# A change to a kernel

A Trainium2 kernel in Tile for eight cores. Each change is traced through the code before it is run; then its result is given, and at the end why.

## The inputs

From the reference program:

~~~python
kernel_name = 'mk_sandwich_d1_jaxref_r8_494994'
~~~

The reference program's inputs, by name, type and shape, before any split over the cores:

~~~text
L0_attn_x: bfloat16 [4, 1024, 128]
L0_attn_w_down_q: bfloat16 [64, 128]
L0_attn_w_down_kv: bfloat16 [64, 128]
L0_attn_w_up_q: bfloat16 [1024, 64]
L0_attn_w_up_k: bfloat16 [1024, 64]
L0_attn_w_up_v: bfloat16 [1024, 64]
L0_attn_w_out: bfloat16 [128, 1024]
L0_attn_ln_scale: bfloat16 [128]
L0_attn_ln_bias: bfloat16 [128]
L0_ffn_router_kernel_DE: bfloat16 [128, 8]
L0_ffn_kernel_gating_EDF: bfloat16 [8, 128, 256]
L0_ffn_kernel_up_EDF: bfloat16 [8, 128, 256]
L0_ffn_kernel_down_EFD: bfloat16 [8, 256, 128]
~~~

## The kernel

This version passes the check below.

~~~python
import numpy as np
from concourse import bass, mybir
dt = mybir.dt
F16, BF, F32 = dt.float16, dt.bfloat16, dt.float32
ACT = mybir.ActivationFunctionType
ALU = mybir.AluOpType
PSUM = bass.MemoryType.PSUM
EPS = 1e-5
NJ = 4
OWN_POS = [0, 1, 6, 7]
PAR_POS = [2, 3, 4, 5]
MAKE_Y = {19: 0, 29: 1, 40: 2, 44: 3}
SEGS = [(256, 256), (0, 128), (128, 128), (512, 256), (768, 256)]
def input_shard_spec():
    return {"L0_attn_x": (("core_a", "core_b"), None, None)}
def _tables():
    inv = 1.0 / 10000.0 ** (np.arange(0, 64, 2, dtype=np.float32) / 64)
    fr = np.outer(np.arange(1024, dtype=np.float32), inv)
    cos = np.concatenate([np.cos(fr), np.cos(fr)], -1)[:, ::2].T
    sin = np.concatenate([np.sin(fr), np.sin(fr)], -1)[:, ::2].T
    C = np.concatenate([cos, cos, cos, cos], 0)
    S = np.concatenate([-sin, sin, -sin, sin], 0)
    tab = np.stack([C, S], 1)
    rope = np.zeros((2, 128, 2, 1024), np.float32)
    for half in range(2):
        for t in range(4):
            own = half * 512 + 4 * np.arange(128) + t
            par = (1 - half) * 512 + 4 * np.arange(128) + t
            rope[half, :, :, OWN_POS[t] * 128 : OWN_POS[t] * 128 + 128] = tab[:, :, own]
            rope[half, :, :, PAR_POS[t] * 128 : PAR_POS[t] * 128 + 128] = tab[:, :, par]
    perm = np.zeros((128, 256), np.float32)
    for h in range(2):
        for i in range(32):
            for two in range(2):
                row = h * 64 + 2 * i + two
                perm[row, h * 64 + two * 32 + i] = 1
                perm[row, 128 + h * 64 + (1 - two) * 32 + i] = 1
    cst = np.concatenate([np.eye(128, dtype=np.float32), perm], 1)
    return rope.astype(np.float16), cst.astype(np.float16)
def kernel(tc, ins, outs):
    nc = tc.nc
    pre = "L0_attn_"
    out = outs[0]
    rope_np, cst_np = _tables()
    rope_d = nc.inline_tensor(rope_np, name="rope_tab")
    cst_d = nc.inline_tensor(cst_np, name="cst_tab")
    x_d = ins[pre + "x"]
    import contextlib
    st = contextlib.ExitStack()
    with st:
        cp = st.enter_context(tc.tile_pool(name="const", bufs=1))
        wp = st.enter_context(tc.tile_pool(name="work", bufs=4))
        pS = st.enter_context(tc.tile_pool(name="pS", bufs=2, space=PSUM))
        pO = st.enter_context(tc.tile_pool(name="pO", bufs=1, space=PSUM))
        pM = st.enter_context(tc.tile_pool(name="pM", bufs=2, space=PSUM))
        pY = st.enter_context(tc.tile_pool(name="pY", bufs=1, space=PSUM))
        snd = [cp.tile([128, 2, 128], F16, name=f"snd{k}") for k in range(2)]
        rcv = [cp.tile([128, 8, 256], F16, name=f"rcv{k}") for k in range(2)]
        mine = cp.tile([128, 4, 128], BF, name="mine")
        PIECES = [(0, 1), (1, 1), (2, 1), (3, 1)]
        STORES = [(0, 1), (1, 1), (2, 2)]
        every_t = [cp.tile([128, 8, n * 128], BF, name=f"every{t}") for t, n in STORES]
        okm = cp.tile([1, 8], F32, name="okm")
        oks = cp.tile([1, 8, 8], F32, name="oks")
        every = [every_t[0][:], every_t[1][:], every_t[2][:, :, 0:128], every_t[2][:, :, 128:256]]
        main = st.enter_context(contextlib.ExitStack())
        cc = main.enter_context(
            tc.collective(
                replica_groups=[list(range(8))],
                shared_outs=[r[:] for r in rcv] + [e[:] for e in every_t] + [oks[:]],
                sems=7,
            )
        )
        main.enter_context(tc.manual_schedule())
        def mm(o, l, r, start=True, stop=True, **kw):
            return nc.tensor.matmul(o, l, r, start=start, stop=stop, **kw)
        def bank(tag="m", dtype=F32):
            if tag == "m":
                return pM.tile([128, 512 if dtype == F32 else 1024], dtype, name="bm", tag="m")
            return {"Y": Y, "pt": Y[:, 256:512].bitcast(F16), "ptb": Y[:, 256:512].bitcast(BF), "ao": Y[:, 128:256], "py": Y[:, 0:128]}[tag]
        Y = pY.tile([128, 512], F32, name="Y")
        held = set()
        def lock(name):
            while name in held:
                yield "hop"
            held.add(name)
        wz = cp.tile([128, 512], F16, name="wz")
        nc.vector.memset(wz[:], 0.0)
        pid = nc.sync.partition_id()
        half = nc.sync.snap(pid & 1)
        ppid = nc.gpsimd.partition_id()
        ph = nc.gpsimd.snap(1 - (ppid & 1))
        pr = nc.s_assert_within(ppid >> 1, 0, 3)
        x_sb = cp.tile([128, 8, 128], BF, name="x_sb")
        cst = cp.tile([128, 384], F16, name="cst")
        rope = cp.tile([128, 2, 1024], F16, name="rope")
        xo = x_d[0, bass.ds(half * 512, 512), :].rearrange("(p t) d -> p t d", t=4)
        xp = x_d[0, bass.ds((1 - half) * 512, 512), :].rearrange("(p t) d -> p t d", t=4)
        nc.sync.dma_start(out=x_sb[:, 0:2, :], in_=xo[:, 0:2, :])
        nc.sync.dma_start(out=x_sb[:, 2:4, :], in_=xp[:, 0:2, :])
        epsh = cp.tile([128, 1], F32, name="epsh")
        nc.vector.memset(epsh[:], float(EPS * EPS / (1.0 + EPS)))
        dummy = cp.tile([128, 1], F32, name="dummy")
        wdn = cp.tile([128, 128], BF, name="wdn")
        nc.scalar.dma_start(out=cst[:], in_=cst_d[:, :])
        nc.scalar.dma_start(out=wdn[0:64, :], in_=ins[pre + "w_down_q"][:, :])
        nc.scalar.dma_start(out=wdn[64:128, :], in_=ins[pre + "w_down_kv"][:, :])
        nc.scalar.activation(dummy[:], epsh[:], ACT.Sqrt)
        sbr = cp.tile([1, 2, 128], BF, name="sbr")
        nc.gpsimd.dma_start(out=sbr[:, 0, :], in_=ins[pre + "ln_scale"][:].unsqueeze(0))
        nc.gpsimd.dma_start(out=sbr[:, 1, :], in_=ins[pre + "ln_bias"][:].unsqueeze(0))
        wqk = cp.tile([128, 4, 128], BF, name="wqk")
        nc.sync.dma_start(out=x_sb[:, 4:6, :], in_=xp[:, 2:4, :])
        nc.sync.dma_start(out=x_sb[:, 6:8, :], in_=xo[:, 2:4, :])
        nc.sync.dma_start(out=wqk[:, :, 0:64], in_=ins[pre + "w_up_q"][bass.ds(half * 512, 512), :].rearrange("(t p) c -> p t c", p=128))
        nc.sync.dma_start(out=wqk[:, :, 64:128], in_=ins[pre + "w_up_k"][bass.ds(half * 512, 512), :].rearrange("(t p) c -> p t c", p=128))
        for a in range(2):
            nc.sync.dma_start(
                out=rope[:, :, 512 * a : 512 * a + 512],
                in_=rope_d[bass.ds(half, 1), :, :, 512 * a : 512 * a + 512].rearrange("o p a b -> p (o a) b"),
            )
        one = cp.tile([1, 1], BF, name="one")
        nc.vector.memset(one[:], 1.0)
        cka = cp.tile([128, 8, 65], F16, name="cka")
        ident = cst[:, 0:128]
        perm = cst[:, 128:384]
        identb = cp.tile([128, 128], BF, name="identb")
        nhalf = cp.tile([128, 4], F32, name="nhalf")
        wv = cp.tile([128, 4, 128], BF, name="wv")
        wT = [cp.tile([128, 4, 256], BF, name=f"wT{s}") for s in range(2)]
        kT = [cp.tile([128, 1024], F16, name=f"kT{j}") for j in range(NJ)]
        qT = [cp.tile([128, 4, 2, 256], F16, name=f"qT{j}") for j in range(NJ)]
        nc.vector.memset(wT[0][64:128], 0.0)
        nc.vector.memset(wT[1][0:64], 0.0)
        nc.gpsimd.memset(nhalf[:], -0.5)
        ones = cp.tile([128, 1], F16, name="ones")
        nc.gpsimd.memset(ones[:], 1.0)
        nc.gpsimd.memset(cka[:, :, 64:65], 1.0)
        def zero(j, e):
            e.memset(qT[j][64:128, :, 0, :], 0.0)
            e.memset(qT[j][0:64, :, 1, :], 0.0)
        zero(0, nc.vector)
        zero(1, nc.gpsimd)
        wdT = cp.tile([128, 128], F16, name="wdT")
        sbf = cp.tile([128, 2], F32, name="sbf")
        bet = cp.tile([128, 1], F32, name="bet")
        wdTu = cp.tile([128, 128], BF, name="wdTu")
        sb2 = cp.tile([128, 2], BF, name="sb2")
        wps = {}
        warm_t = pS.tile([128, 1024], F32, name="S")
        def warm(n):
            for k in range(n):
                mm(warm_t[:, 512 * (k % 2) : 512 * (k % 2) + 512], wz[:, 0:128], wz[:])
        def down_weight():
            ps = wps["d"] = bank("m")
            mm(ps[:, 0:128], wdn[:], ident)
            warm(4)
            for k in range(2):
                mm(ps[:, 384 + k : 385 + k], sbr[:, k, :], one[:])
            nc.scalar.copy(wdTu[:], ps[:, 0:128])
            nc.vector.tensor_copy(sbf[:], ps[:, 384:386])
            nc.vector.tensor_scalar(wdT[:], ps[:, 0:128], sbf[:, 0:1], float((1.0 + EPS) ** -0.5), ALU.mult, ALU.mult)
            nc.vector.tensor_copy(sb2[:], ps[:, 384:386])
        def down_bias():
            mm(wps["d"][:, 256:257], wdTu[:], sb2[:, 1:2])
        def up_mm(j2):
            ps = wps[j2] = bank("m")
            for k in range(2):
                mm(ps[:, k * 256 : k * 256 + 256], wqk[:, 2 * j2 + k, :], perm)
        def up_copy(j2, s):
            r = slice(64 * s, 64 * s + 64)
            nc.scalar.copy(wT[s][r, 2 * j2 : 2 * j2 + 2, :].rearrange("p a b -> p (a b)"), wps[j2][r, :])
        bsx = cp.tile([128, 8, 6], F32, name="bsx")
        mvx = cp.tile([128, 8, 2], F32, name="mvx")
        rh = cp.tile([128, 8], F32, name="rh")
        ry = cp.tile([128, 8], F32, name="ry")
        nbx = cp.tile([128, 4], F32, name="nbx")
        xn = cp.tile([128, 8, 128], F16, name="xn")
        xnT = cp.tile([128, 1024], F16, name="xnT")
        cT = cp.tile([128, 1024], F16, name="cT")
        def g_stats(g, mid=None):
            for i in range(4 * g, 4 * g + 4):
                nc.vector.bn_stats(bsx[:, i, :], x_sb[:, i, :])
                if i == 5:
                    nc.vector.tensor_copy(bet[:], wps["d"][:, 256:257])
            for i in range(4 * g, 4 * g + 4):
                nc.vector.bn_aggr(mvx[:, i, :], bsx[:, i, :])
            if mid:
                mid()
            s = slice(4 * g, 4 * g + 4)
            nc.scalar.activation(rh[:, s], mvx[:, s, 1], ACT.Sqrt, bias=epsh[:, 0:1])
            nc.vector.reciprocal(rh[:, s], rh[:, s])
            if g == 1:
                nc.vector.scalar_tensor_tensor(nbx[:], mvx[:, 4:8, 0], -1.0, rh[:, 4:8], ALU.mult, ALU.mult)
        def g_norm(g):
            for i in range(4 * g, 4 * g + 4):
                if g == 1:
                    nc.scalar.activation(xn[:, i, :], x_sb[:, i, :], ACT.Identity, bias=nbx[:, i - 4 : i - 3], scale=rh[:, i : i + 1])
                    continue
                nc.vector.tensor_scalar(xn[:, i, :], x_sb[:, i, :], mvx[:, i, 0:1], rh[:, i : i + 1], ALU.subtract, ALU.mult)
        def g_trans(g):
            pt = bank("pt")
            for i in range(4 * g, 4 * g + 4):
                nc.tensor.transpose(pt[:, (i % 4) * 128 : (i % 4) * 128 + 128], xn[:, i, :], ident)
            if g == 0:
                nc.scalar.copy(xnT[:, 0:512], pt)
            else:
                nc.vector.tensor_copy(xnT[:, 512:1024], pt)
        def g_lat(g):
            sl = slice(512 * g, 512 * g + 512)
            pc = bank("m")
            mm(pc[:], wdT[:], xnT[:, sl])
            if g == 0:
                nc.scalar.activation(cT[:, sl], pc[:], ACT.Identity, bias=bet[:, 0:1])
            else:
                for h in range(2):
                    c = slice(256 * h, 256 * h + 256)
                    nc.vector.tensor_scalar(cT[:, 512 + 256 * h : 768 + 256 * h], pc[:, c], bet[:, 0:1], None, ALU.add)
        def g_cka(g):
            pt = bank("pt")
            for i in range(4):
                c0 = 512 * g + i * 128
                nc.tensor.transpose(pt[:, i * 128 : i * 128 + 128], cT[:, c0 : c0 + 128], ident)
            nc.vector.tensor_copy(cka[:, 4 * g : 4 * g + 4, 0:64], pt[:, 0:512].rearrange("p (t c) -> p t c", t=4)[:, :, 64:128])
        ntag = [0]
        def unit(j, isk, u, eng=None, tags=("m", "m", "Y"), mid=None):
            isk = int(isk)
            cs = slice(256 * u, 256 * u + 256)
            p = bank(tags[ntag[0] % len(tags)])
            ntag[0] += 1
            for s in range(2):
                mm(p[:, 256 * s : 256 * s + 256], wT[isk][:, j, 128 * s : 128 * s + 128], cT[:, cs])
            if mid:
                mid()
            t = wp.tile([128, 2, 256], F16, name="rp", bufs=8)
            nc.vector.tensor_mul(t[:], p[:].rearrange("p (s c) -> p s c", s=2), rope[:, :, cs])
            e = eng or nc.gpsimd
            e2 = eng or (nc.vector if len(tags) > 1 else nc.gpsimd)
            if isk:
                e.tensor_add(kT[j][:, cs], t[:, 0, :], t[:, 1, :])
            else:
                for h in range(2):
                    r = slice(64 * h, 64 * h + 64)
                    (e, e2)[h].tensor_add(qT[j][r, u, h, :], t[r, 0, :], t[r, 1, :])
        rl_all = cp.tile([128, 8, 8], F32, name="rl_all")
        blocks = []
        for si, (q0, C) in enumerate(SEGS):
            for j in range(NJ):
                nb = 4 if C == 256 else 2
                for b in range(nb):
                    blocks.append((si, q0, C, j, b, nb))
        Sb, Pb, Ob, Onb = {}, {}, {}, {}
        def QK(i):
            if i >= len(blocks):
                return
            si, q0, C, j, b, nb = blocks[i]
            S = Sb[i] = pS.tile([128, 1024], F32, name="S")
            nk = 512 // C
            u, o = q0 // 256, q0 % 256
            for kk in range(nk):
                kt = b * nk + kk
                mm(S[:, kk * 2 * C : kk * 2 * C + 2 * C], kT[j][:, kt * 128 : kt * 128 + 128], qT[j][:, u, :, o : o + C])
        def EXP(i):
            P = Pb[i] = wp.tile([128, 1024], BF, name="P", bufs=6)
            nc.scalar.activation(P[:], Sb.pop(i)[:], ACT.Exp, scale=0.125)
        def PV(i):
            si, q0, C, j, b, nb = blocks[i]
            nk, nq = 512 // C, C // 128
            P = Pb.pop(i)
            if b == 0:
                Ob[0] = pO.tile([128, 512], F32, name="O")
            Ov = Ob[0][:, 0 : 2 * nq * 66].rearrange("p (h t c) -> p h t c", h=2, t=nq)
            for kk in range(nk):
                kt = b * nk + kk
                for h in range(2):
                    for t in range(nq):
                        mm(
                            Ov[:, h, t, 0:65],
                            P[:, (2 * kk + h) * C + t * 128 : (2 * kk + h) * C + t * 128 + 128],
                            cka[:, kt, :],
                            start=(kt == 0 and h == 0 and t == 0),
                            stop=(kt == 7 and h == 1 and t == nq - 1),
                            skip_group_check=True,
                        )
            if b == nb - 1:
                if j == 0:
                    Onb[si] = wp.tile([128, nq, 512], F16, name="On", bufs=3)
                On = Onb[si]
                t0 = q0 // 128
                rl = rl_all[:, t0 : t0 + nq, 2 * j : 2 * j + 2].rearrange("p t h -> p h t")
                nc.vector.reciprocal(rl, Ov[:, :, :, 64])
                nc.vector.tensor_tensor(
                    On[:, :, j * 128 : j * 128 + 128].rearrange("p t (h c) -> p h t c", h=2),
                    Ov[:, :, :, 0:64],
                    rl.unsqueeze(3).to_broadcast([128, 2, nq, 64]),
                    ALU.mult,
                )
        wo = cp.tile([128, 512], BF, name="wo")
        M = cp.tile([128, 4, 128], F16, name="M")
        wr = cp.tile([128, 8], BF, name="wr")
        wg = cp.tile([128, 8, 256], BF, name="wg")
        wu = cp.tile([128, 8, 256], BF, name="wu")
        wdw = cp.tile([128, 8, 2, 128], BF, name="wdw")
        def late_loads():
            nc.vector.tensor_copy(wo[0:1, 0:1], cT[0:1, 1023:1024])
            nc.sync.dma_start(out=wo[:], in_=ins[pre + "w_out"][:, bass.ds(half * 512, 512)])
            wv_d = ins[pre + "w_up_v"][bass.ds(half * 512, 512), :].rearrange("(t h p) c -> h p t c", h=2, p=64)
            nc.sync.dma_start(out=wv[0:64, :, 0:64], in_=wv_d[0])
            nc.sync.dma_start(out=wv[64:128, :, 64:128], in_=wv_d[1])
            nc.sync.dma_start(out=wr[:], in_=ins["L0_ffn_router_kernel_DE"][:, :])
            nc.sync.dma_start(out=wg[:], in_=ins["L0_ffn_kernel_gating_EDF"][:, :, :].rearrange("e d f -> d e f"))
            nc.sync.dma_start(out=wu[:], in_=ins["L0_ffn_kernel_up_EDF"][:, :, :].rearrange("e d f -> d e f"))
            nc.sync.dma_start(out=wdw[:], in_=ins["L0_ffn_kernel_down_EFD"][:, :, :].rearrange("e (a p) d -> p e a d", p=128))
        y_sb = cp.tile([128, 4, 128], F32, name="y_sb")
        H = "hop"
        def build_M():
            woT = cp.tile([128, 4, 128], BF, name="woT")
            yield from lock("Y")
            for k in range(4):
                nc.tensor.transpose(bank("ptb")[:, k * 128 : k * 128 + 128], wo[:, k * 128 : k * 128 + 128], identb[:])
            yield H
            nc.vector.tensor_copy(woT[:].rearrange("p a b -> p (a b)"), bank("ptb"))
            yield H
            held.discard("Y")
            ps = bank("m")
            for k in range(4):
                mm(ps[:, k * 128 : k * 128 + 128], wv[:, k, :], woT[:, k, :])
            nc.vector.tensor_copy(M[:].rearrange("p a b -> p (a b)"), ps[:])
        xc = cp.tile([128, 2, 128], F32, name="xc")
        vx2 = cp.tile([128, 2], F32, name="vx2")
        x1m = cp.tile([128, 2, 128], F32, name="x1m")
        def make_xc():
            for t in range(2):
                i = OWN_POS[2 + t]
                nc.gpsimd.tensor_scalar(xc[:, t, :], x_sb[:, i, :], mvx[:, i, 0:1], None, ALU.subtract)
            nc.gpsimd.tensor_scalar(vx2[:], mvx[:, 6:8, 1], 1.0 + EPS, None, ALU.add)
        def make_y(ts):
            for t in ts:
                i = OWN_POS[t]
                nc.gpsimd.tensor_scalar(ry[:, t : t + 1], mvx[:, i, 1:2], EPS, None, ALU.add)
                nc.gpsimd.tensor_tensor(ry[:, t : t + 1], ry[:, t : t + 1], nhalf[:, 0:1], ALU.pow)
                nc.gpsimd.tensor_scalar(y_sb[:, t, :], x_sb[:, i, :], mvx[:, i, 0:1], ry[:, t : t + 1], ALU.subtract, ALU.mult)
        def late_units():
            for j in range(NJ):
                yield from lock("Y")
                unit(j, False, 3, tags=("Y",))
                yield H
                held.discard("Y")
        def out_proj(On, t, mid=None):
            yield H
            yield from lock("Y")
            pt = bank("pt")
            for j in range(NJ):
                nc.tensor.transpose(pt[:, j * 128 : j * 128 + 128], On[:, t, j * 128 : j * 128 + 128], ident)
            yield H
            OnT = wp.tile([128, 4, 128], F16, name="OnT")
            nc.vector.tensor_copy(OnT[:].rearrange("p a b -> p (a b)"), pt[:])
            if mid:
                mid()
            yield H
            yield H
            ao_ps = bank("ao")
            for j in range(NJ):
                mm(ao_ps[:, 0:128], OnT[:, j, :], M[:, j, :], start=(j == 0), stop=(j == NJ - 1))
            yield H
        sent = set()
        def send_partial(On, k):
            yield H
            yield from lock("Y")
            pt = Y[:].bitcast(F16)
            for t in range(2):
                for j in range(NJ):
                    nc.tensor.transpose(pt[:, (4 * t + j) * 128 : (4 * t + j) * 128 + 128], On[:, t, j * 128 : j * 128 + 128], ident)
            yield H
            OnT = wp.tile([128, 8, 128], F16, name="OnT2", bufs=1)
            nc.vector.tensor_copy(OnT[:].rearrange("p a b -> p (a b)"), pt)
            yield H
            yield H
            for t in range(2):
                for j in range(NJ):
                    mm(Y[:, t * 128 : t * 128 + 128], OnT[:, 4 * t + j, :], M[:, j, :], start=(j == 0), stop=(j == NJ - 1))
            yield H
            nc.vector.tensor_copy(snd[k][:].rearrange("p t d -> p (t d)"), Y[:, 0:256])
            held.discard("Y")
            yield H
            sent.add(k)
            inc = cc.remote_dma_broadcast_einops(rcv[k][:], snd[k][:].rearrange("p t d -> p (t d)"), remote_sem=cc.sems[k], repeat="R p f -> S p R f")
            cc.wait_inc(cc.sems[k], inc, acquire=[rcv[k][:]])
        def add_partial(yr, t, n):
            r = rcv[t // 2][:].rearrange("p (a b) f -> p a b f", b=2)
            c = (t % 2) * 128
            rv = r[:, bass.ds(pr, 1), bass.ds(ph, 1), c : c + n * 128]
            y3 = y_sb[:, t : t + n, :].rearrange("p t d -> p (t d)")
            nc.gpsimd.tensor_add(yr[:].rearrange("p t d -> p (t d)").unsqueeze(1).unsqueeze(1), y3.unsqueeze(1).unsqueeze(1), rv)
        def publish(k):
            t, n = PIECES[k]
            sem = cc.sems[2 + k]
            inc = cc.remote_dma_broadcast_einops(every[k], mine[:, t : t + n, :].rearrange("p t d -> p (t d)"), remote_sem=sem, repeat="R p f -> S p R f")
            cc.wait_inc(sem, inc, acquire=[every[k]])
        def store(k):
            t, n = STORES[k]
            ov = out[:, :, :].flatten_outer_dims().rearrange("(r p t) d -> p r t d", r=8, p=128)
            nc.sync.dma_start(out=ov[:, :, t : t + n, :], in_=every_t[k][:].rearrange("p r (t d) -> p r t d", t=n))
        def ln_rstd(src, res, hops=True):
            bs = wp.tile([128, 6], F32, name="bs")
            mv = wp.tile([128, 2], F32, name="mv", bufs=8)
            r = wp.tile([128, 1], F32, name="r", bufs=8)
            nc.vector.bn_stats(bs[:], src)
            yield 200
            nc.vector.bn_aggr(mv[:], bs[:])
            yield 100
            nc.vector.tensor_scalar(r[:], mv[:, 1:2], EPS, None, ALU.add)
            nc.gpsimd.tensor_tensor(r[:], r[:], nhalf[:, 0:1], ALU.pow)
            res[:] = [mv[:, 0:1], r[:]]
            if hops:
                yield H
                yield H
        def tail(On, ti, t):
            yr = wp.tile([128, 1, 128], F32, name="yr")
            yield from out_proj(On, ti, lambda: add_partial(yr, t, 1))
            ao = wp.tile([128, 128], F32, name="ao")
            nc.vector.tensor_add(ao[:], bank("ao"), yr[:, 0, :])
            held.discard("Y")
            yield 200
            yield from tail_rest(ao, t, mine, lambda: publish(t))
        def tail_rest(ao, t, dest, done):
            st_ = []
            yield from ln_rstd(ao[:], st_, False)
            x1 = wp.tile([128, 128], F32, name="x1")
            nc.gpsimd.tensor_scalar(x1[:], ao[:], st_[0], st_[1], ALU.subtract, ALU.mult)
            nc.gpsimd.tensor_add(x1[:], x1[:], x_sb[:, OWN_POS[t], :])
            yield H
            yield H
            yield H
            yield from ln_rstd(x1[:], st_)
            th = wp.tile([128, 128], F16, name="th")
            nc.vector.tensor_scalar(th[:], x1[:], st_[0], st_[1], ALU.subtract, ALU.mult)
            yield H
            yield from lock("Y")
            pt = bank("pt")
            nc.tensor.transpose(pt[:, 0:128], th[:], ident)
            yield H
            tT = wp.tile([128, 128], F16, name="tT")
            nc.vector.tensor_copy(tT[:], pt[:, 0:128])
            yield H
            mm(bank("ao")[:, 0:8], tT[:], wr[:])
            W = wp.tile([128, 8], F32, name="W")
            def router():
                lg = wp.tile([128, 8], F32, name="lg")
                nc.vector.tensor_copy(lg[:], bank("ao")[:, 0:8])
                held.discard("Y")
                yield 70
                srt = wp.tile([128, 8], F32, name="srt")
                nc.vector.max(srt[:], lg[:])
                yield 70
                nm = wp.tile([128, 1], F32, name="nm")
                nc.vector.tensor_scalar(nm[:], srt[:, 0:1], -1.0, None, ALU.mult)
                yield H
                ex = wp.tile([128, 8], F32, name="ex")
                sm = wp.tile([128, 1], F32, name="sm")
                nc.scalar.activation(ex[:], srt[:], ACT.Exp, bias=nm[:, 0:1], accum_out=sm[:, 0:1])
                yield H
                d = wp.tile([128, 1], F32, name="d")
                nc.vector.reciprocal(sm[:], sm[:])
                yield 70
                nc.vector.scalar_tensor_tensor(d[:], ex[:, 1:2], -1.0, sm[:], ALU.add, ALU.mult)
                yield H
                tt = wp.tile([128, 1], F32, name="tt")
                nc.scalar.activation(tt[:], d[:], ACT.Tanh, scale=-0.5)
                yield H
                w2 = wp.tile([128, 2], F32, name="w2")
                W2 = wp.tile([128, 8], F32, name="W2")
                nc.vector.tensor_scalar(w2[:, 0:1], tt[:], -0.25, 0.25, ALU.mult, ALU.add)
                nc.vector.tensor_scalar(w2[:, 1:2], tt[:], 0.5, None, ALU.mult)
                yield 140
                nc.vector.tensor_scalar(W2[:], lg[:], srt[:, 1:2], w2[:, 0:1], ALU.is_ge, ALU.mult)
                nc.vector.tensor_scalar(W[:], lg[:], srt[:, 0:1], w2[:, 1:2], ALU.is_equal, ALU.mult)
                yield 140
                nc.vector.tensor_add(W[:], W[:], W2[:])
                yield H
                state["w"] = True
            state = {}
            bg.append(router())
            yield from lock("experts")
            acc = wp.tile([128, 128], F32, name="acc")
            pgu, tg, hh = {}, {}, {}
            for e in range(9):
                if e < 8:
                    p = pgu[e] = bank("m")
                    for f in range(2):
                        mm(p[:, f * 128 : f * 128 + 128], wg[:, e, f * 128 : f * 128 + 128], tT[:])
                    for f in range(2):
                        mm(p[:, 256 + f * 128 : 384 + f * 128], wu[:, e, f * 128 : f * 128 + 128], tT[:])
                    tg[e] = wp.tile([128, 256], F16, name="tg")
                    nc.scalar.activation(tg[e][:], p[:, 0:256], ACT.Tanh, scale=0.5)
                if e >= 1:
                    p, t_ = pgu.pop(e - 1), tg.pop(e - 1)
                    nc.vector.scalar_tensor_tensor(t_[:], t_[:], 1.0, p[:, 0:256], ALU.add, ALU.mult)
                    yield 330
                    hh[e - 1] = wp.tile([128, 256], F16, name="hh", bufs=9)
                    nc.vector.tensor_mul(hh[e - 1][:], t_[:], p[:, 256:512])
                    yield 330
                yield H
            while not state.get("w"):
                yield H
            pys = []
            acc1 = wp.tile([128, 128], F32, name="acc1")
            for a in range(3):
                if a < 2:
                    pys.append(bank("m"))
                    for n in range(4 * a, 4 * a + 4):
                        for f in range(2):
                            mm(pys[a][:, (n % 4) * 128 : (n % 4) * 128 + 128], hh[n][:, f * 128 : f * 128 + 128], wdw[:, n, f, :], start=(f == 0), stop=(f == 1))
                if a > 0:
                    for n in range(4 * a - 4, 4 * a):
                        py = pys[a - 1][:, (n % 4) * 128 : (n % 4) * 128 + 128]
                        ac = (acc, acc1)[n % 2]
                        if n < 2:
                            nc.vector.tensor_scalar(ac[:], py, W[:, n : n + 1], None, ALU.mult)
                        else:
                            nc.vector.scalar_tensor_tensor(ac[:], py, W[:, n : n + 1], ac[:], ALU.mult, ALU.add)
                        yield 263
                if a == 1:
                    held.discard("experts")
                if a < 2:
                    yield H
            nc.vector.tensor_add(acc[:], acc[:], acc1[:])
            yield H
            yield from ln_rstd(acc[:], st_, False)
            nc.gpsimd.tensor_scalar(acc[:], acc[:], st_[0], st_[1], ALU.subtract, ALU.mult)
            nc.gpsimd.tensor_add(dest[:, t, :], acc[:], x1[:])
            done()
        OnTl = cp.tile([128, 2, 4, 128], F16, name="OnTl")
        yr = cp.tile([128, 2, 128], F32, name="yr2")
        def early_last(On):
            while 1 not in sent:
                yield H
            add_partial(yr, 2, 2)
            yield from lock("Y")
            pt = Y[:].bitcast(F16)
            for t in range(2):
                for j in range(NJ - 1):
                    nc.tensor.transpose(pt[:, t * 512 + j * 128 : t * 512 + j * 128 + 128], On[:, t, j * 128 : j * 128 + 128], ident)
            yield H
            nc.vector.tensor_copy(OnTl[:, :, 0:3, :].rearrange("p t a b -> p t (a b)"), pt.rearrange("p (t c) -> p t c", t=2)[:, :, 0:384])
            held.discard("Y")
        def last_tail(On):
            V = nc.vector
            while early in bg:
                run_bg(1000)
            nc.scalar.activation(dummy[:], epsh[:], ACT.Silu)
            warm = pS.tile([128, 1024], F32, name="S")
            for k in range(2):
                mm(warm[:, (k % 2) * 512 : (k % 2) * 512 + 512], ident, xnT[:, 0:512])
            pt = bank("m", F16)
            for t in range(2):
                nc.tensor.transpose(pt[:, t * 128 : t * 128 + 128], On[:, t, 384:512], ident)
            for k in range(1):
                mm(warm[:, (k % 2) * 512 : (k % 2) * 512 + 512], ident, xnT[:, 0:512])
            V.tensor_copy(OnTl[:, :, 3, :], pt[:, 0:256].rearrange("p (t c) -> p t c", t=2))
            for t in range(2):
                for j in range(NJ):
                    mm(Y[:, t * 128 : t * 128 + 128], OnTl[:, t, j, :], M[:, j, :], start=(j == 0), stop=(j == NJ - 1))
            ao = cp.tile([128, 2, 128], F32, name="ao2")
            V.tensor_add(ao[:].rearrange("p t d -> p (t d)"), Y[:, 0:256], yr[:].rearrange("p t d -> p (t d)"))
            def ln2(src, name):
                bs = cp.tile([128, 2, 6], F32, name=name + "b")
                mv = cp.tile([128, 2, 2], F32, name=name + "m")
                r = cp.tile([128, 2], F32, name=name + "r")
                for t in range(2):
                    V.bn_stats(bs[:, t, :], src[:, t, :])
                for t in range(2):
                    V.bn_aggr(mv[:, t, :], bs[:, t, :])
                V.tensor_scalar(r[:], mv[:, :, 1], EPS, None, ALU.add)
                nc.gpsimd.tensor_tensor(r[:], r[:], nhalf[:, 0:2], ALU.pow)
                return mv, r
            for k in range(14):
                mm(warm[:, (k % 2) * 512 : (k % 2) * 512 + 512], ident, xnT[:, 0:512])
            x1 = cp.tile([128, 2, 128], F32, name="x12")
            cj = cp.tile([128, 2, 128], F32, name="cj")
            cov = cp.tile([128, 2], F32, name="cov")
            mv1, r1 = ln2(ao, "l1")
            run_bg(1000)
            for t in range(2):
                V.tensor_tensor_reduce(cj[:, t, :], ao[:, t, :], xc[:, t, :], 2.0 / 128.0, 0.0, ALU.mult, ALU.add, cov[:, t : t + 1])
            dao = cp.tile([128, 2, 128], F32, name="dao")
            for t in range(2):
                V.tensor_scalar(dao[:, t, :], ao[:, t, :], mv1[:, t, 0:1], None, ALU.subtract)
            v2 = cp.tile([128, 2], F32, name="v2")
            r2 = cp.tile([128, 2], F32, name="r2")
            V.scalar_tensor_tensor(v2[:], r1[:], -EPS, cov[:], ALU.mult, ALU.add)
            for t in range(2):
                V.scalar_tensor_tensor(v2[:, t : t + 1], v2[:, t : t + 1], r1[:, t : t + 1], vx2[:, t : t + 1], ALU.mult, ALU.add)
            nc.gpsimd.tensor_tensor(r2[:], v2[:], nhalf[:, 0:2], ALU.pow)
            for t in range(2):
                V.scalar_tensor_tensor(x1[:, t, :], dao[:, t, :], r1[:, t : t + 1], xc[:, t, :], ALU.mult, ALU.add)
            th = cp.tile([128, 2, 128], F16, name="th2")
            for t in range(2):
                V.tensor_scalar(th[:, t, :], x1[:, t, :], r2[:, t : t + 1], None, ALU.mult)
            guard_rows()
            run_bg(1000)
            pt = bank("pt")
            for t in range(2):
                nc.tensor.transpose(pt[:, t * 128 : t * 128 + 128], th[:, t, :], ident)
            tT = cp.tile([128, 256], F16, name="tT2")
            V.tensor_copy(tT[:], pt[:, 0:256])
            while bg:
                run_bg(1000)
            pl = Y[:, 0:16]
            for t in range(2):
                mm(pl[:, 8 * t : 8 * t + 8], tT[:, t * 128 : t * 128 + 128], wr[:])
            sg, pu = {}, {}
            def gates(k):
                pg = pS.tile([128, 1024], F32, name="S")
                for e in (2 * k, 2 * k + 1):
                    for f in range(2):
                        c = (e % 2) * 512 + f * 256
                        mm(pg[:, c : c + 256], wg[:, e, f * 128 : f * 128 + 128], tT[:])
                sg[k] = wp.tile([128, 1024], F16, name="sg")
                for h in range(2):
                    nc.scalar.activation(sg[k][:, 512 * h : 512 * h + 512], pg[:, 512 * h : 512 * h + 512], ACT.Silu)
            def ups(e):
                p = pu[e] = bank("m")
                for f in range(2):
                    mm(p[:, f * 256 : f * 256 + 256], wu[:, e, f * 128 : f * 128 + 128], tT[:])
                if e == 5:
                    move(e)
            def move(e):
                if True:
                    p = pu[e]
                    pu[e] = wp.tile([128, 512], F16, name="pus", bufs=2)
                    nc.scalar.copy(pu[e][:], p[:])
            lg = cp.tile([128, 2, 8], F32, name="lg2")
            srt = cp.tile([128, 2, 8], F32, name="srt2")
            ex = cp.tile([128, 2, 8], F32, name="ex2")
            dn = cp.tile([128, 2, 8], F32, name="dn2")
            sm = cp.tile([128, 2], F32, name="sm2")
            d = cp.tile([128, 2], F32, name="d2")
            tt = cp.tile([128, 2], F32, name="tt2")
            w2 = cp.tile([128, 2, 2], F32, name="w22")
            W = cp.tile([128, 2, 8], F32, name="W2")
            W2 = cp.tile([128, 2, 8], F32, name="W22")
            hh, py = {}, {}
            def mul(e):
                hh[e] = wp.tile([128, 512], F16, name="hh2", bufs=8)
                V.tensor_mul(hh[e][:], sg[e // 2][:, (e % 2) * 512 : (e % 2) * 512 + 512], pu[e][:])
            def down(e):
                b, c = {0: ("O", 0), 2: ("O", 256), 1: ("Y", 0), 3: ("Y", 256), 4: ("S", 0), 6: ("S", 256), 7: ("m7", 0), 5: ("m5", 0)}[e]
                if b not in py:
                    py[b] = Y if b == "Y" else bank("m") if b[0] == "m" else (pO.tile([128, 512], F32, name="O") if b == "O" else pS.tile([128, 1024], F32, name="S"))
                p = py[e] = py[b][:, c : c + 256]
                for t in range(2):
                    for f in range(2):
                        mm(p[:, t * 128 : t * 128 + 128], hh[e][:, f * 256 + t * 128 : f * 256 + t * 128 + 128], wdw[:, e, f, :], start=(f == 0), stop=(f == 1))
            acc = cp.tile([128, 2, 128], F32, name="acc2")
            accp = cp.tile([128, 2, 128], F32, name="accp")
            bs3 = cp.tile([128, 2, 6], F32, name="bs3")
            mv3 = cp.tile([128, 2, 2], F32, name="mv3")
            r3 = cp.tile([128, 2], F32, name="r3")
            def add(e, t):
                p = py[e][:, t * 128 : t * 128 + 128]
                if e == 0:
                    V.tensor_scalar(acc[:, t, :], p, W[:, t, 0:1], None, ALU.mult)
                else:
                    V.scalar_tensor_tensor(acc[:, t, :], p, W[:, t, e : e + 1], acc[:, t, :], ALU.mult, ALU.add)
            def aw(e):
                w = accp if e == 1 else wp.tile([128, 2, 128], F32, name="aw")
                for t in range(2):
                    nc.scalar.mul(w[:, t, :], py[e][:, t * 128 : t * 128 + 128], W[:, t, e : e + 1])
                if e != 1:
                    for t in range(2):
                        nc.gpsimd.tensor_add(accp[:, t, :], accp[:, t, :], w[:, t, :])
            for t in range(2):
                nc.gpsimd.tensor_scalar(x1m[:, t, :], x1[:, t, :], mvx[:, OWN_POS[2 + t], 0:1], None, ALU.add)
            gates(0)
            V.tensor_copy(lg[:].rearrange("p t e -> p (t e)"), pl)
            for t in range(2):
                V.max(srt[:, t, :], lg[:, t, :])
            V.tensor_tensor(ex[:], srt[:], srt[:, :, 0:1].to_broadcast([128, 2, 8]), ALU.subtract)
            nc.scalar.activation(ex[:], ex[:], ACT.Tanh, scale=0.5)
            ups(0)
            guard_count(pO.tile([128, 512], F32, name="O"))
            ups(1)
            gates(1)
            mul(0)
            V.tensor_scalar(dn[:], ex[:], -1.0, 1.0, ALU.mult, ALU.add)
            ups(2)
            mul(1)
            V.reciprocal(dn[:], dn[:])
            ups(3)
            gates(2)
            mul(2)
            V.scalar_tensor_tensor(ex[:], ex[:], 1.0, dn[:], ALU.add, ALU.mult)
            ups(4)
            mul(3)
            V.reduce_sum(sm[:], ex[:], axis=mybir.AxisListType.X)
            ups(5)
            V.reciprocal(sm[:], sm[:])
            down(0)
            V.scalar_tensor_tensor(d[:], ex[:, :, 1], -1.0, sm[:], ALU.add, ALU.mult)
            nc.scalar.activation(tt[:], d[:], ACT.Tanh, scale=-0.5)
            gates(3)
            V.tensor_tensor(W2[:], lg[:], srt[:, :, 1:2].to_broadcast([128, 2, 8]), ALU.is_ge)
            V.tensor_tensor(W[:], lg[:], srt[:, :, 0:1].to_broadcast([128, 2, 8]), ALU.is_equal)
            mul(4)
            down(1)
            ups(6)
            V.tensor_scalar(w2[:, :, 0], tt[:], -0.5, 0.5, ALU.mult, ALU.add)
            V.tensor_tensor(W[:], W[:], tt[:].unsqueeze(2).to_broadcast([128, 2, 8]), ALU.mult)
            V.tensor_tensor(W2[:], W2[:], w2[:, :, 0:1].to_broadcast([128, 2, 8]), ALU.mult)
            mul(5)
            V.tensor_add(W[:], W[:], W2[:])
            down(2)
            down(3)
            ups(7)
            move(7)
            aw(1)
            mul(6)
            aw(3)
            down(4)
            down(5)
            down(6)
            aw(5)
            add(0, 0)
            add(0, 1)
            mul(7)
            down(7)
            guard_send()
            for e in (2, 4, 6, 7):
                for t in range(2):
                    add(e, t)
            for t in range(2):
                V.tensor_add(acc[:, t, :], acc[:, t, :], accp[:, t, :])
            for t in range(2):
                V.bn_stats(bs3[:, t, :], acc[:, t, :])
            for t in range(2):
                V.bn_aggr(mv3[:, t, :], bs3[:, t, :])
            for t in range(2):
                V.tensor_scalar(r3[:, t : t + 1], mv3[:, t, 1:2], EPS, None, ALU.add)
                nc.gpsimd.tensor_tensor(r3[:, t : t + 1], r3[:, t : t + 1], nhalf[:, 0:1], ALU.pow)
            for t in range(2):
                V.tensor_scalar(acc[:, t, :], acc[:, t, :], mv3[:, t, 0:1], None, ALU.subtract)
            for t in range(2):
                V.scalar_tensor_tensor(mine[:, 2 + t, :], acc[:, t, :], r3[:, t : t + 1], x1m[:, t, :], ALU.mult, ALU.add)
                publish(2 + t)
        RANGE = (1e-30, 1e30)
        okt = cp.tile([128, 64], F32, name="okt")
        okf = cp.tile([128, 64], F16, name="okf")
        bad = cp.tile([1, 1], F32, name="bad")
        badi = cp.tile([1, 1], dt.int32, name="badi")
        def guard_rows():
            rl = rl_all[:].rearrange("p a b -> p (a b)")
            nc.vector.tensor_scalar(okt[:], rl, RANGE[0], RANGE[1], ALU.max, ALU.min)
            nc.vector.tensor_tensor(okf[:], okt[:], rl, ALU.is_equal)
        def guard_count(ps):
            mm(ps[0:1, 0:64], ones[:], okf[:])
            nc.vector.reduce_sum(okm[:], ps[0:1, 0:64].rearrange("p (a b) -> p a b", a=8), axis=mybir.AxisListType.X)
        def guard_send():
            sem = cc.sems[6]
            inc = cc.remote_dma_broadcast_einops(oks[:], okm[:], remote_sem=sem, repeat="R p f -> S p R f")
            cc.wait_inc(sem, inc, acquire=[oks[:]])
        def guard_flag():
            nc.vector.reduce_sum(bad[:], oks[:].rearrange("p a b -> p (a b)"), axis=mybir.AxisListType.X)
            nc.vector.tensor_scalar(badi[:], bad[:], 65535.5, None, ALU.is_lt)
        def fallback():
            V = nc.vector
            fin = cp.tile([128, 4, 128], BF, name="fin")
            allf = cp.tile([128, 8, 512], BF, name="allf")
            aos = [cp.tile([128, 128], F32, name=f"ao_f{t}") for t in range(4)]
            for t in range(4):
                nc.gpsimd.tensor_copy(aos[t][:], y_sb[:, t, :])
            with tc.For_i(0, 2, 1) as hh:
                if True:
                    r = bass.ds(hh * 512, 512)
                    nc.sync.dma_start(out=wqk[:, :, 0:64], in_=ins[pre + "w_up_q"][r, :].rearrange("(t p) c -> p t c", p=128))
                    nc.sync.dma_start(out=wqk[:, :, 64:128], in_=ins[pre + "w_up_k"][r, :].rearrange("(t p) c -> p t c", p=128))
                    nc.sync.dma_start(out=wo[:], in_=ins[pre + "w_out"][:, r])
                    wv_d = ins[pre + "w_up_v"][r, :].rearrange("(t h p) c -> h p t c", h=2, p=64)
                    nc.sync.dma_start(out=wv[0:64, :, 0:64], in_=wv_d[0])
                    nc.sync.dma_start(out=wv[64:128, :, 64:128], in_=wv_d[1])
                    for j2 in range(2):
                        up_mm(j2)
                        up_copy(j2, 0)
                        up_copy(j2, 1)
                    for _ in build_M():
                        pass
                    for j in range(NJ):
                        for u in range(4):
                            unit(j, True, u, V, tags=("m",))
                        for u in (0, 3):
                            unit(j, False, u, V, tags=("m",))
                    for t in range(4):
                        c0 = OWN_POS[t] * 128
                        u, o = c0 // 256, c0 % 256
                        On = wp.tile([128, 512], F16, name="Onf", bufs=2)
                        for j in range(NJ):
                            for h in range(2):
                                S = pS.tile([128, 1024], F32, name="S")
                                for c in range(2):
                                    mm(S[:, c * 512 : c * 512 + 512], qT[j][:, u, h, o : o + 128], kT[j][:, c * 512 : c * 512 + 512])
                                mx = wp.tile([128, 1], F32, name="mx")
                                V.reduce_max(mx[:], S[:], axis=mybir.AxisListType.X)
                                V.tensor_scalar(mx[:], mx[:], -0.125, None, ALU.mult)
                                P = wp.tile([128, 1024], BF, name="P", bufs=6)
                                l = wp.tile([128, 1], F32, name="lf")
                                nc.scalar.activation(P[:], S[:], ACT.Exp, bias=mx[:, 0:1], scale=0.125, accum_out=l[:, 0:1])
                                pt = bank("m", BF)
                                for kt in range(8):
                                    nc.tensor.transpose(pt[:, kt * 128 : kt * 128 + 128], P[:, kt * 128 : kt * 128 + 128], identb[:])
                                PT = wp.tile([128, 1024], BF, name="PTf", bufs=2)
                                V.tensor_copy(PT[:], pt[:])
                                O = pO.tile([128, 512], F32, name="O")
                                for kt in range(8):
                                    mm(O[:, 0:64], PT[:, kt * 128 : kt * 128 + 128], cka[:, kt, 0:64], start=(kt == 0), stop=(kt == 7))
                                V.reciprocal(l[:], l[:])
                                V.tensor_scalar(On[:, j * 128 + h * 64 : j * 128 + h * 64 + 64], O[:, 0:64], l[:, 0:1], None, ALU.mult)
                        for _ in out_proj(On[:].unsqueeze(1), 0):
                            pass
                        V.tensor_add(aos[t][:], bank("ao"), aos[t][:])
                        held.discard("Y")
                for t in range(4):
                    bg.append(tail_rest(aos[t], t, fin, lambda: None))
                    while bg:
                        run_bg(1000)
            with tc.collective(replica_groups=[list(range(8))], shared_outs=[allf[:]], sems=1) as c2:
                inc = c2.remote_dma_broadcast_einops(allf[:], fin[:].rearrange("p t d -> p (t d)"), remote_sem=c2.sems[0], repeat="R p f -> S p R f")
                c2.wait_inc(c2.sems[0], inc, acquire=[allf[:]])
            ov = out[:, :, :].flatten_outer_dims().rearrange("(r p t) d -> p r (t d)", r=8, p=128)
            nc.gpsimd.dma_start(out=ov, in_=allf[:])
        bg = []
        def run_bg(budget):
            live = list(bg)
            while live and budget > 0:
                for g in list(live):
                    try:
                        c = next(g)
                    except StopIteration:
                        bg.remove(g)
                        live.remove(g)
                        continue
                    if c == H:
                        live.remove(g)
                    else:
                        budget -= c
        warm(7)
        g_stats(0)
        g_norm(0)
        down_weight()
        g_trans(0)
        up_mm(0)
        up_copy(0, 0)
        down_bias()
        warm(1)
        g_stats(1, lambda: g_lat(0))
        warm(3)
        up_copy(0, 1)
        zero(2, nc.gpsimd)
        zero(3, nc.gpsimd)
        nc.gpsimd.memset(wv[:], 0.0)
        nc.gpsimd.tensor_copy(identb[:], ident)
        unit(0, False, 1, nc.vector, tags=("Y",))
        unit(0, True, 0, nc.vector, tags=("m",))
        g_norm(1)
        nc.scalar.activation(dummy[:], epsh[:], ACT.Exp)
        def second_half():
            warm(4)
            g_trans(1)
        unit(0, True, 1, nc.vector, tags=("m",), mid=second_half)
        QK(0)
        EXP(0)
        g_lat(1)
        QK(1)
        EXP(1)
        unit(0, True, 2, nc.vector, tags=("m",))
        unit(0, True, 3, nc.vector, tags=("Y",))
        up_mm(1)
        up_copy(1, 0)
        up_copy(1, 1)
        nblk = len(blocks)
        first_unit = {0: 1, 1: 0, 3: 2, 4: 3}
        LOOK = 5
        todo = []
        for i, (si, q0, C, j, b, nb) in enumerate(blocks):
            if b == 0 and si in first_unit and i > 0:
                todo.append((i, j, False, first_unit[si]))
            if si == 0 and i > 3:
                todo.append((i, j, True, b))
        def next_unit(*tags, eng=None):
            _, j, isk, u = todo.pop(0)
            unit(j, isk, u, eng, tags=tags)
        QK(2)
        EXP(2)
        next_unit("m", "m")
        next_unit("m", eng=nc.vector)
        g_cka(0)
        QK(3)
        EXP(3)
        next_unit("m")
        QK(4)
        g_cka(1)
        next_unit("m")
        PV(0)
        EXP(4)
        next_unit("m")
        QK(5)
        PV(1)
        PV(2)
        EXP(5)
        next_unit("m", "m")
        QK(6)
        next_unit("Y")
        PV(3)
        for i in range(6, nblk + 1):
            if i < nblk:
                EXP(i)
                QK(i + 1)
            if i == 7:
                late_loads()
            closes = blocks[i - 1][4] == blocks[i - 1][5] - 1
            if closes and i < 32:
                PV(i - 1)
            n = 0
            while todo and (todo[0][0] <= i + LOOK and n < 2 or i > 9 and n < 1 and (i < 19 or i % 2 == 0)):
                next_unit(*(("m", "m", "Y") if i < 13 else ("m",)))
                n += 1
            if i in MAKE_Y:
                make_y([MAKE_Y[i]])
            if i == 36:
                make_xc()
            if i == 12:
                bg.append(build_M())
            run_bg(1000)
            if i == 6:
                PV(4)
            if not closes or i >= 32:
                PV(i - 1)
            si, q0, C, j, b, nb = blocks[i - 1]
            if j == NJ - 1 and closes:
                On = Onb[si]
                if si in (0, 3):
                    bg.insert(0, send_partial(On, si // 3))
                elif si in (1, 2):
                    bg.append(tail(On, 0, si - 1))
            if i == nblk - 3:
                early = early_last(Onb[4])
                bg.insert(0, early)
        last_tail(Onb[4])
        while bg:
            run_bg(1000)
        for k in range(3):
            store(k)
        guard_flag()
        any_bad = nc.values_load(badi[0:1, 0:1])
        main.close()
        with tc.If(any_bad, preferred_fallthrough_block=False):
            fallback()
~~~

## The check

Each version is built for the chip and then run in the instruction-level simulator with its race detector on. The run must end, and the outputs must be finite and agree with the reference within bounds. A version can fail by a data race, a semaphore race, a deadlock, NaN or inf, wrong values, a read of memory that it has not written, or a refusal by the build. The simulator fills memory that was never written with NaN and refuses most reads of bytes that still belong to an earlier tile. Tile gives a tile its slot at its first write; tiles of one tag take their slots in the order in which the code first writes them, while other ready work may be reordered; a deadlock over slots is found when the kernel is built.

## Change 1, to the kernel above

~~~diff
--- before.py
+++ after.py
@@ -84,6 +84,8 @@
             while name in held:
                 yield "hop"
             held.add(name)
+        b85 = cp.tile([128, 1], F32, name="b85")
+        nc.vector.memset(b85[:], 50.0)
         wz = cp.tile([128, 512], F16, name="wz")
         nc.vector.memset(wz[:], 0.0)
         pid = nc.sync.partition_id()
@@ -262,7 +264,7 @@
                 mm(S[:, kk * 2 * C : kk * 2 * C + 2 * C], kT[j][:, kt * 128 : kt * 128 + 128], qT[j][:, u, :, o : o + C])
         def EXP(i):
             P = Pb[i] = wp.tile([128, 1024], BF, name="P", bufs=6)
-            nc.scalar.activation(P[:], Sb.pop(i)[:], ACT.Exp, scale=0.125)
+            nc.scalar.activation(P[:], Sb.pop(i)[:], ACT.Exp, scale=0.125, bias=b85[:, 0:1])
         def PV(i):
             si, q0, C, j, b, nb = blocks[i]
             nk, nq = 512 // C, C // 128
~~~

### Trace

1. The hunks.
   - Hunk 1 adds `b85`, a [128, 1] F32 tile in `cp` (bufs=1, own tag), and `nc.vector.memset(b85[:], 50.0)` before the `wz` memset.
   - Hunk 2 adds `bias=b85[:, 0:1]` to the `EXP(i)` activation. It touches the `P` values and what derives from them: `O`, `rl_all`, `On` and the guard. No PSUM tag, semaphore or index changes.

2. Operand legality and first write. The Trainium skill says ACTIVATE computes `func(scale * in + bias)` and takes a [128,1] per-partition pointer bias. `b85` is F32, starts at partition 0 and covers all 128 partitions, as `P` and `S` do. Could `EXP(0)` read it before the memset lands? The memset is on Vector and the reader on Scalar, so a wait is needed. `b85` is a pool tile accessed under its own name, so the read-after-write is tracked and the wait generated. The whole tile is written once, before any `EXP`, and nothing rewrites it. Closed by `nc.vector.memset(b85[:], 50.0)`.

3. Neighbours and space. The next Vector instruction is the memset of `wz`, a disjoint tile, so no hazard arises there. On Scalar the function remains Exp, with only the bias operand new. `b85` adds 4 data bytes per partition before padding; the growth is small, and no other tile shares its tag.

4. Does exp overflow? The argument is 0.125·s + 50. With x = 0.125·s near 0, P is about e^50 = 5.2e21. BF16 has the fp32 exponent range, up to about 3.4e38 = e^88.7, so P stays finite while x is below about 38.7. Before the change the bound was 88.7. The drawn weights' scale is not printed, so the bound on x cannot be computed; `xn` is layer-normed, which with fan-in-scaled weights would leave x of a few units.

5. PV by hand. For a `C` = 256 segment, `b` = 0..3, `nk` = 2 and `kt` runs 0..7. Each output sums 8·128 = 1024 terms. Column 64 of `cka` is 1.0, so the denominator is e^50 · Σe^x, about 5.3e24 for x near 0. Columns 0:64 hold latents, giving sums of similar or lesser scale. PSUM accumulates in fp32, so these are finite. In the first block (`b` = 0), a middle one and the last (`b` = 3) the factor e^50 is identical, so no block of a row gets a different shift. The two-block `C` = 128 segments use the same `EXP`.

6. Does normalisation cancel it? `nc.vector.reciprocal(rl, Ov[:, :, :, 64])` gives about 1.9e-25, a normal fp32 value. The `On` multiply uses the same `rl`: 5e24 · 1.9e-25 is order 1. `On` is F16, but of `Ov`, `rl` and `On` only this final value is stored narrow. e^50 cancels exactly in algebra. Adding 50 rounds the argument by about 2e-6, far below BF16's rounding of P, whose relative error does not depend on scale.

7. Does the guard misfire? `guard_rows` clips `rl` to (1e-30, 1e30) and tests equality with itself. The value 1.9e-25 is inside. The lower limit is reached when Σe^x exceeds 1e30 / 5.2e21 = 1.9e8, that is e^19. With 1024 keys of moderate x the sum is in the thousands, so every `okf` is 1. Each core's count is 128·64 = 8192, and eight cores give 65536, above 65535.5, so `badi` is 0 and `fallback` is skipped.

8. What if a row did cross e^19? The count falls, `any_bad` becomes 1 and `fallback()` recomputes with `V.reduce_max` and its own bias `mx`; it never calls `EXP` nor reads `b85`. That path yields correct values for a finite excess. Only x above 38.7 would put inf into `P` on the way.

9. Other Exp users. The router's `ACT.Exp` in `tail_rest` has its own `nm` bias, and the later tail uses Tanh and Silu. Neither reads `P`. `send_partial`, `early_last` and `last_tail` consume the already normalised `On`, so no factor escapes. The remote sends keep their sizes and increments.

10. Forecast. No ordering, slot or legality fault appears. The change is a constant softmax shift. The riskiest new effect is the range of `P`, `O` and `rl`; BF16 and fp32 hold it for moderate scores, `nc.vector.reciprocal(rl, Ov[:, :, :, 64])` cancels it, and the guard limit 1e-30 lies five decades below the typical value. What remains open is unusually large scores turning `P` to inf. A pass is expected.

Verdict before the run: it passes the check (chance of passing: 90 in 100).

### Result

The version passed the check.

## Why change 1 passed

A near version produced NaN or inf:

~~~text
concourse.bass_interp.WorkerFailure: Worker process crashed during simulation: 1 (exit code 1), 2 (exit code 1), 3 (exit code 1), 4 (exit code 1), 5 (exit code 1), 6 (exit code 1), 7 (exit code 1), 8 (exit code 1)
Worker 1 raised bass_rust.NonfiniteError: dt.float32@S_324_set:[[1024, 128], [1, 1024]]_acted has 58437 nonfinite elements, 44.583892822265625%
(The other workers' errors are in this exception's `raised`, and on stderr.)
~~~

From that version to this one:

~~~diff
--- before.py
+++ after.py
@@ -86,5 +86,5 @@
             held.add(name)
         b85 = cp.tile([128, 1], F32, name="b85")
-        nc.vector.memset(b85[:], 88.0)
+        nc.vector.memset(b85[:], 50.0)
         wz = cp.tile([128, 512], F16, name="wz")
         nc.vector.memset(wz[:], 0.0)
~~~

The easiest place to break was the range of `EXP(i)`. The Trainium skill gives ACTIVATE as `func(scale * in + bias)`, computed in fp32, so each element is e^(50 + x) with x = 0.125·s. That stays finite while x is below about 38.7, since fp32 ends near e^88.7.

The line that keeps it right is `nc.vector.memset(b85[:], 50.0)`. The near version wrote 88.0, which left room only for x up to about 0.7. Its message reports 58437 nonfinite elements, 44.58% of the 128 × 1024 fp32 elements of `S_324_set…acted`, whose access pattern `[[1024, 128], [1, 1024]]` lists [step, count] pairs. Name and pattern match the activation of a whole `S` tile, as in `EXP(i)`; `gates` activates halves of 512 columns, and the Exp in `fallback()` subtracts the row maximum first. In that tile that many scores passed the small margin, and the message names a point before `PV` or the reciprocal.

With 50.0 the factor e^50 multiplies `Ov[:, :, :, 64]` and `Ov[:, :, :, 0:64]` alike, and `nc.vector.reciprocal(rl, Ov[:, :, :, 64])` followed by the `ALU.mult` into `On` cancels it. If a row's sum of e^x passes about 1.9e8, `rl` falls below 1e-30 and `any_bad` selects `fallback()`, whose Exp uses its own `mx` bias. The rule comes from the code, the fp32 range and the message.

On a chip. No chip run of this version is shown, and a pass in the simulator leaves that open.

The trace in hindsight. The forecast was right. Step 4 named the margin of about 38.7 that the near version lacked; steps 5 and 6 add finite fp32 sums and algebraic cancellation, on which the output rests if the guard does not fire.

Recounted: 1024 terms times 5.2e21 is about 5.3e24, its reciprocal 1.9e-25; 1e30 / 5.2e21 is 1.9e8, about e^19; 8 × 8192 is 65536.

Step 4 ("x of a few units") and step 7 ("the sum is in the thousands") rest on a guess about unprinted inputs. The near run, with 44.58% of one tile nonfinite, shows that many scores exceed about 0.7 but does not fix the sums. The pass settles that no overflow was met. It does not show whether `fallback()` ran; step 8 covers that case.

To carry over. When a constant is added inside a softmax exponent, check the largest score plus that constant against the fp32 limit near 88.7, then check the summed denominator and its reciprocal against any range guard; algebraic cancellation helps only while every intermediate stays finite.
